# A change to a kernel

A Trainium2 kernel in raw Bass. Each change is traced through the code before it is run; then its result is given, and at the end why.

## The inputs

From the reference program:

~~~python
kernel_name = 'mk_perceiver_d2_seqx_r8_276f8c'
~~~

The reference program's inputs, by name, type and shape:

~~~text
x: float32 [8, 64, 512]
ctx_4096: float32 [8, 1601, 512]
L0_xattn_Wq: float32 [512, 4096]
L0_xattn_bq: float32 [4096]
L0_xattn_Wkv: float32 [512, 2048]
L0_xattn_bkv: float32 [2048]
L0_xattn_Wo: float32 [4096, 512]
L0_xattn_bo: float32 [512]
L0_attn_W_in: float32 [2048, 512]
L0_attn_conv_w: float32 [1024, 4]
L0_attn_conv_b: float32 [1024]
L0_attn_W_x: float32 [64, 1024]
L0_attn_W_dt: float32 [1024, 32]
L0_attn_b_dt: float32 [1024]
L0_attn_A_log: float32 [1024, 16]
L0_attn_D: float32 [1024]
L0_attn_W_out: float32 [512, 1024]
L0_ffn_weight: float32 [512, 512]
L0_ffn_bias: float32 [512]
L1_attn_wq: float32 [512, 512]
L1_attn_wk: float32 [512, 512]
L1_attn_wv: float32 [512, 512]
L1_attn_wo: float32 [512, 512]
L1_ffn_w_gate: float32 [8, 170, 64]
L1_ffn_w_up: float32 [8, 170, 64]
L1_ffn_w_down: float32 [8, 64, 170]
~~~

## The kernel

This version passes the check below. Parts that the changes do not touch are left out, as marked.

~~~python
from contextlib import ExitStack
import numpy as np
import concourse.bass as bass
from concourse import mybir
from concourse.alu_op_type import AluOpType as ALU
F32 = mybir.dt.float32
F32R = mybir.dt.float32r
ACT = mybir.ActivationFunctionType
AX_X = mybir.AxisListType.X
AX_XY = mybir.AxisListType.XY
P = 128
class Scope:
    def __init__(self, nc, name, side=None):
        self.nc, self.name, self.side, self.stack, self.sems = nc, name, side, ExitStack(), []
# ... lines 15 to 22 left out
    def sb(self, name, shape, dt=F32):
        return self.stack.enter_context(self.nc.sbuf_tensor(f"{self.name}_{name}", shape, dt, side=self.side))
    def ps(self, name, shape):
        return self.stack.enter_context(self.nc.psum_tensor(f"{self.name}_{name}", shape, F32))
    def sem(self, name):
        self.sems.append(self.nc.alloc_semaphore(f"{self.name}_{name}"))
        return self.sems[-1]
    def block(self):
        return self.stack.enter_context(self.nc.Block())
def apart(eng, passed):
    eng.sem_inc(passed, 1)
def product(nc, out, left, right, first, last):
    nc.tensor.matmul(out, left[0], right[0], start=first, stop=False)
    nc.tensor.matmul(out, left[0], right[1], start=False, stop=False)
    return nc.tensor.matmul(out, left[1], right[0], start=False, stop=last)
def even_tiles(n, most=512):
    count = -(-n // most)
    step = -(-n // (2 * count)) * 2
# ... lines 41 to 44 left out
        _, _, KC, self.S = ctx_t.shape
        self.SE = self.S + self.S % 2
        self.TILES = even_tiles(self.SE)
        self.raw = scope.sb("raw", [P, 2, KC, self.TILES[0][1]])
# ... lines 49 to 72 left out
        NKV, _, KC, D = wk.shape
# ... lines 74 to 100 left out
        KC = self.wk_hi.shape[2]
# ... lines 102 to 117 left out
        B, NKV, _, GL = o_dram.shape
        G, H = wo.shape[2:]
        self.nc, self.o_dram, self.wo = nc, o_dram, wo
        self.B, self.G, self.H, self.GL, self.NKV = B, G, H, GL, NKV
# ... lines 122 to 184 left out
    def product(self, r, o, w, first, last):
        rs = slice(r * P, (r + 1) * P)
        return product(self.nc, self.banks[r], tuple(t[:, rs] for t in o), w, first, last)
# ... lines 188 to 191 left out
def cross_attention(nc, context, early, output, s_ps, st, wk, wv, ident, q_dram, o_dram):
    B, _, KC, S = context.ctx_t.shape
# ... lines 194 to 196 left out
    NU = NQ // P
# ... lines 198 to 224 left out
    with Scope(nc, "xa") as sc:
# ... lines 226 to 257 left out
        o_full, sum_full, rden_set, on_set, o_free = (
            sc.sem(n) for n in ("o_full", "sum_full", "rden_set", "on_set", "o_free"))
        o_out = output.o_out
        block = sc.block()
# ... lines 262 to 354 left out
            def low(b, j, start=0):
                for p in range(start, NP):
                    pool.wait_ge(hi_set, unit(b, j) * NP + p + 1)
                    nc.gpsimd.tensor_tensor(by_chunk(pt_lo, p), scored(j, p).rearrange("p g q c -> p g c q"),
                                            by_chunk(pt_hi, p).bitcast(F32), ALU.subtract).then_inc(lo_set, 1)
# ... lines 360 to 386 left out
        def _(pe):
# ... lines 388 to 442 left out
            def project(g, rows_of):
                for r in rows_of:
                    output.first_product(pe, g, r)
# ... lines 446 to 507 left out
        def _(act):
# ... lines 509 to 539 left out
            def high(b, j, p):
                act.wait_ge(exp_set, unit(b, j) * NP + p + 1)
                act.wait_ge(o_full, unit(b, j) + 1)
                nc.scalar.activation(by_chunk(pt_hi, p), scored(j, p).rearrange("p g q c -> p g c q"),
                                     ACT.Copy).then_inc(hi_set, 1)
# ... lines 545 to 631 left out
        def _(dve):
# ... lines 633 to 681 left out
            def summed_in_two(b, j, h):
                n = unit(b, j)
                done = (n + 1) // 2 * 2
# ... lines 685 to 694 left out
            def low(b, j, p):
                dve.wait_ge(hi_set, unit(b, j) * NP + p + 1)
                nc.vector.tensor_tensor(by_chunk(pt_lo, p), scored(j, p).rearrange("p g q c -> p g c q"),
                                        by_chunk(pt_hi, p).bitcast(F32), ALU.subtract).then_inc(lo_dve, 1)
# ... lines 699 to 762 left out
class Chain:
    def __init__(self, eng, sem, start=0):
        self.eng, self.sem, self.count = eng, sem, start
    def __call__(self, ins):
        self.count += 1
        ins.then_inc(self.sem, 1)
        self.eng.wait_ge(self.sem, self.count)
def layernorm_transposed(nc, name, x_sb, xt_hi, xt_lo, ident, load=None, prepare=None, arrival=None, first_weights=None,
                         eps=1e-5):
    _, RT, H = x_sb.shape
    KC = H // P
    with Scope(nc, name) as sc:
        xn = sc.sb("xn", [P, RT, H])
# ... lines 776 to 779 left out
        eps_sb = sc.sb("eps", [P, 1])
        t_ps = sc.ps("t_ps", [P, RT, 512])
        first = sc.sb("first", [P, 1])
        own, eps_set, var_set, std_set, rstd_set, xn_set, t_full, hi_set = (
            sc.sem(n) for n in ("own", "eps_set", "var_set", "std_set", "rstd_set", "xn_set", "t_full", "hi_set"))
        block = sc.block()
# ... lines 786 to 790 left out
        def _(sp):
            if load:
                load(sp)
        @block.gpsimd
        def _(pool):
            if prepare:
                prepare(pool)
            if first_weights:
                first_weights.low_half(pool)
        @block.vector
        def _(dve):
            step = Chain(dve, own)
            nc.vector.memset(eps_sb[:, :], eps).then_inc(eps_set, 1)
            def inverse(r):
                dve.wait_ge(std_set, r + 1)
                nc.vector.reciprocal(rstd[:, r:r + 1], std[:, r:r + 1]).then_inc(rstd_set, 1)
                dve.wait_ge(rstd_set, r + 1)
                nc.vector.tensor_scalar(xn[:, r, :], x_sb[:, r, :], mv[:, r, 0:1], rstd[:, r:r + 1],
                                        ALU.subtract, ALU.mult).then_inc(xn_set, 1)
# ... lines 810 to 817 left out
            for r in range(RT if xt_lo is not None else 0):
                dve.wait_ge(hi_set, r + 1)
                nc.vector.tensor_tensor(rows(xt_lo, r), bank(r), rows(xt_hi, r).bitcast(F32), ALU.subtract)
# ... lines 821 to 823 left out
        def _(act):
# ... lines 825 to 829 left out
            for r in range(RT):
                act.wait_ge(t_full, r + 1)
                nc.scalar.activation(rows(xt_hi, r), bank(r), ACT.Copy).then_inc(hi_set, 1)
                if first_weights and r == 0:
                    first_weights.high(act)
        @block.tensor
        def _(pe):
            if arrival:
                pe.wait_ge(arrival.ident_in, 16)
            for r in range(RT):
                pe.wait_ge(xn_set, r + 1)
                for k in range(KC):
# ... lines 842 to 854 stand in the diff
        self.eps_set, self.x_set, self.stats_set, self.var_set, self.std_set, self.rstd_set, self.xn_set, self.turned, \
            self.xt_hi_set, self.xt_lo_set = (
                scope.sem(n) for n in ("eps_set", "x_set", "stats_set", "var_set", "std_set", "rstd_set",
                                       "xn_set", "turned", "xt_hi_set", "xt_lo_set"))
    def rows(self, t, r):
        return t[:, :, r * P:(r + 1) * P]
    def bank(self, r):
        return self.place(r).rearrange("p (k c) -> p k c", k=self.KC)
    def begin(self):
        self.nc.vector.memset(self.eps_sb[:, :], self.eps).then_inc(self.eps_set, 1)
    def statistics(self, dve, r):
        dve.wait_ge(self.x_set, r + 1)
        self.nc.vector.bn_stats(self.stats[:, r, :], self.x_sb[:, r, :]).then_inc(self.stats_set, 1)
        dve.wait_ge(self.stats_set, r + 1)
        self.nc.vector.bn_aggr(self.mv[:, r, :], self.stats[:, r, :]).then_inc(self.var_set, 1)
    def scaled(self, dve, r):
# ... lines 871 to 873 left out
        if r >= self.slots:
            dve.wait_ge(self.turned, r - self.slots + 1)
        self.nc.vector.tensor_scalar(self.xn[:, r % self.slots, :], self.x_sb[:, r, :], self.mv[:, r, 0:1], self.rstd[:, r:r + 1],
                                     ALU.subtract, ALU.mult).then_inc(self.xn_set, 1)
    def low(self, dve, r):
        dve.wait_ge(self.xt_hi_set, r + 1)
        self.nc.vector.tensor_tensor(self.rows(self.xt_lo, r), self.bank(r), self.rows(self.xt_hi, r).bitcast(F32),
                                     ALU.subtract).then_inc(self.xt_lo_set, 1)
    def first_root(self, act):
        act.wait_ge(self.eps_set, 1)
        self.nc.scalar.activation(self.root[:, :], self.eps_sb[:, :], ACT.Sqrt)
    def deviation(self, act, r):
        act.wait_ge(self.var_set, r + 1)
        self.nc.scalar.activation(self.std[:, r:r + 1], self.mv[:, r, 1:2], ACT.Sqrt,
                                  bias=self.eps_sb[:, 0:1]).then_inc(self.std_set, 1)
    def high(self, act, r):
        act.wait_ge(self.turned, r + 1)
        self.nc.scalar.activation(self.rows(self.xt_hi, r), self.bank(r), ACT.Copy).then_inc(self.xt_hi_set, 1)
    def turn(self, pe, r):
        pe.wait_ge(self.xn_set, r + 1)
        for k in range(self.KC):
            ks = slice(k * P, (k + 1) * P)
            end = self.nc.tensor.transpose(self.place(r)[:, ks], self.xn[:, r % self.slots, ks], self.ident[:, :])
        end.then_inc(self.turned, 1)
# ... lines 898 to 901 left out
class Arrival:
    def __init__(self, nc, scope, x, identity, x_sb, ident, ones):
        self.nc, self.x, self.identity, self.x_sb, self.ident, self.ones = nc, x, identity, x_sb, ident, ones
        self.RT = x_sb.shape[1]
        self.x_in, self.ident_in = [scope.sem(f"x_in{r}") for r in range(self.RT)], scope.sem("ident_in")
# ... lines 907 to 913 left out
class FirstWeights:
    def __init__(self, nc, scope, raw, hi, lo, arrived, hi_set, lo_set):
        self.nc, self.arrived, self.hi_set, self.lo_set = nc, arrived, hi_set, lo_set
        KC = raw.shape[1]
        self.parts = [tuple(t[:, h * KC // 2:(h + 1) * KC // 2] for t in (raw, hi, lo)) for h in range(2)]
        self.hi_half, self.lo_half = scope.sem("hi_half"), scope.sem("lo_half")
    def high(self, act):
        act.wait_ge(self.arrived, 16)
        for raw, hi, _ in self.parts:
            self.nc.scalar.activation(hi, raw, ACT.Copy).then_inc(self.hi_half, 1)
        act.sem_inc(self.hi_set, 1)
    def low_half(self, pool):
        raw, hi, lo = self.parts[0]
# ... lines 927 to 929 left out
        raw, hi, lo = self.parts[1]
# ... lines 931 to 933 left out
def queries(nc, x_sb, ident, xt_hi, xt_lo, wq, bq, q_dram, context, early, arrival):
    NKV, _, KC, GD = wq.shape
# ... lines 936 to 938 left out
    R = xt_hi.shape[2]
    with Scope(nc, "q") as sc:
        raw = sc.sb("raw", [P, 2, KC, GD])
# ... lines 942 to 957 left out
        block = sc.block()
        @block.gpsimd
        def _(pool):
            context.split_first(pool)
            early.split(pool)
# ... lines 963 to 1001 left out
        def _(dve):
            def low(n, i):
                dve.wait_ge(w_hi_set, n + 1)
                nc.vector.tensor_tensor(w_lo[:, i], raw[:, i], w_hi[:, i].bitcast(F32),
                                        ALU.subtract).then_inc(w_lo_set, 1)
# ... lines 1007 to 1027 left out
class ProjectionInputs:
    def __init__(self, nc, scope, x_sb, w_in):
        self.nc, self.w_in = nc, w_in
        _, RT, H = x_sb.shape
        KC = H // P
        self.xt_hi, self.xt_lo = (scope.sb(n, [P, KC, RT * P], F32R) for n in ("xt_hi", "xt_lo"))
        self.raw = scope.sb("raw", [P, 2, 2, KC, P])
# ... lines 1035 to 1044 left out
def attention_output(nc, x_sb, ident, output, spare, bo, ahead):
    B, NKV, G, H = output.B, output.NKV, output.G, output.H
    L = output.GL // G
    RT = B * L // P
    LAST = NKV - 1
    with Scope(nc, "wo") as sc:
# ... lines 1051 to 1053 left out
        t_ps = sc.ps("t_ps", [P, RT - 1, 512])
        places = [t_ps[:, r, :] for r in range(RT - 1)] + [spare]
        norm = RowNorm(nc, sc, x_sb, ahead.xt_hi, ahead.xt_lo, ident, lambda r: places[r], slots=2)
        bias_in = sc.sem("bias_in")
        hi_set, lo_set, used, done, bias_set = (sc.sem(n) for n in ("hi_set", "lo_set", "used", "done", "bias_set"))
        block = sc.block()
# ... lines 1060 to 1076 left out
        def _(pool):
            ahead.split(pool)
# ... lines 1079 to 1136 left out
def mamba_project(nc, ahead, w_in, conv_w, conv_b, w_x, u_sb, gate_sb, ssm_sb, B):
    DC, _, _, KC, _ = w_in.shape
    K = conv_w.shape[2]
    N = w_x.shape[2]
    xt_hi, xt_lo, raw = ahead.xt_hi, ahead.xt_lo, ahead.raw
    R = xt_hi.shape[2]
    RT = R // P
    L = R // B
    with Scope(nc, "mp") as sc:
# ... lines 1146 to 1165 left out
        block = sc.block()
# ... lines 1167 to 1176 left out
        def _(pool):
            nc.gpsimd.memset(xpad[:, :, :, 0:K - 1], 0.0).then_inc(pad_set, 1)
            pool.wait_ge(small_in, 48)
            split_on_pool(nc, pool, wx_hi[:, :, :], wx_lo[:, :, :], wx_raw[:, :, :], wx_hi_set, 1).then_inc(wx_set, 1)
        @block.tensor
        def _(pe):
            def ssm(c):
# ... lines 1184 to 1186 left out
                for r in range(RT):
                    rs = slice(r * P, (r + 1) * P)
# ... lines 1189 to 1274 left out
def mamba_parameters(nc, ssm_sb, u_sb, w_dt, b_dt, a_log, d_skip, ident, b_all, c_diag, c_all, dt_sb, dtu, a_sb, dk, work,
                     bc_dram, b_in, c_in, eps=1e-6):
    _, RT, N = ssm_sb.shape
    NS, DC, R = b_all.shape[1], dt_sb.shape[1], dt_sb.shape[2]
    RANK = N - 2 * NS
    HN = NS // len(b_in)
# ... lines 1281 to 1283 left out
        eps_sb = sc.sb("eps", [P, 1])
# ... lines 1285 to 1290 left out
        t_ps = sc.ps("t_ps", [P, 512])
        d_ps = sc.ps("d_ps", [P, 4, 512])
        small_in, own, ms_set, std_set, nrm_set, t_full, bc_set, bc_out, steps_set = (
            sc.sem(n) for n in ("small_in", "own", "ms_set", "std_set", "nrm_set", "t_full", "bc_set", "bc_out", "steps_set"))
        d_full, d_abs, d_read, e_set, ln_set, dt_set, scan_in, a_exp, a_set = (
            sc.sem(n) for n in ("d_full", "d_abs", "d_read", "e_set", "ln_set", "dt_set", "scan_in", "a_exp", "a_set"))
        block = sc.block()
# ... lines 1298 to 1399 left out
def mamba_scan(nc, u_sb, gate_sb, b_all, c_diag, c_all, b_in, c_in, dt_sb, dtu, a_sb, dk, d_bu, h_c, w_out, wo_raw, ident):
    DC, R = dt_sb.shape[1:]
    NS = b_all.shape[1]
    RT = c_diag.shape[2]
    DB, HN, B, L = d_bu.shape[1:]
    NH = NS // HN
    HC = h_c.shape[1]
# ... lines 1407 to 1424 left out
        block = sc.block()
# ... lines 1426 to 1432 left out
        def _(sp):
            sp.dma_start(wo_raw[:, :, :], w_out).then_inc(next_in, 16)
            sp.wait_ge(next_in, 16)
# ... lines 1436 to 1496 left out
            def output(c):
                dve.wait_ge(y_full, NH * (c + 1))
                nc.vector.tensor_tensor(gate_sb[:, c, :], y_ps[:, c % 2, :], gate_sb[:, c, :], ALU.mult).then_inc(y_out, 1)
# ... lines 1500 to 1562 left out
def mamba_output(nc, x_sb, y_sb, raw, following):
    DC, R = y_sb.shape[1:]
    H = raw.shape[2]
    RT = R // P
# ... lines 1567 to 1569 left out
        ps = sc.ps("ps", [P, RT, 512])
        hi_set, lo_set, done = (sc.sem(n) for n in ("hi_set", "lo_set", "done"))
        following.place(sc)
        block = sc.block()
        @block.sync
        def _(sp):
            following.load(sp)
        @block.scalar
        def _(act):
            for c in range(DC):
                nc.scalar.activation(y_hi[:, c, :], y_sb[:, c, :], ACT.Copy).then_inc(hi_set, 1)
                nc.scalar.activation(w_hi[:, c, :], raw[:, c, :], ACT.Copy).then_inc(hi_set, 1)
# ... lines 1582 to 1602 left out
def mamba(nc, x_sb, ident, B, ahead, held, w_in, conv_w, conv_b, w_x, w_dt, b_dt, a_log, d_skip, w_out,
          following):
    RT = x_sb.shape[1]
    H = x_sb.shape[2]
    R = RT * P
    DC = w_in.shape[0]
    NS = a_log.shape[2]
    with Scope(nc, "mamba") as sc:
        u_sb, gate_sb = sc.sb("u", [P, DC, R]), sc.sb("gate", [P, DC, R])
        wo_raw = sc.sb("wo_raw", [P, DC, H])
        with Scope(nc, "mamba_a") as sc1:
# ... lines 1614 to 1620 left out
            a_sb, dk = sc1.sb("a_sb", [P, DC, NS]), sc1.sb("dk", [P, DC])
            bc_dram = nc.dram_tensor("bc_scratch", (2 * NS, R), F32, kind="Internal").ap()
# ... lines 1623 to 1632 left out
class TernaryWeights:
    def __init__(self, nc, scope, w, bias):
        self.nc, self.w, self.bias = nc, w, bias
        KC, H = w.shape[1:]
# ... lines 1637 to 1639 left out
        self.w_in, self.own, self.part_set, self.tot_full = (
            scope.sem(n) for n in ("w_in", "own", "part_set", "tot_full"))
    def place(self, scope):
        self.raw, self.neg, self.tern = (scope.sb(n, list(self.w.shape)) for n in ("raw", "neg", "tern"))
# ... lines 1644 to 1646 left out
        nc, raw, neg, tern, part = self.nc, self.raw, self.neg, self.tern, self.part
        step = Chain(dve, self.own)
        dve.wait_ge(self.w_in, 16)
        step(nc.vector.tensor_scalar(neg[:, :, :], raw[:, :, :], -0.5, None, ALU.is_lt))
        step(nc.vector.scalar_tensor_tensor(out=tern[:, :, :], in0=raw[:, :, :], scalar=0.5, in1=neg[:, :, :],
                                            op0=ALU.is_gt, op1=ALU.subtract))
# ... lines 1653 to 1658 left out
    def totals(self, pe, bank, ones):
        pe.wait_ge(self.part_set, 1)
        self.nc.tensor.matmul(bank[:, 0:2], ones[:, :], self.part[:, :], start=True, stop=True).then_inc(self.tot_full, 1)
# ... lines 1662 to 1668 left out
        step(nc.vector.scalar_tensor_tensor(out=scale[:, :], in0=scale[:, :], scalar=tot[:, 1:2], in1=few[:, :],
                                            op0=ALU.mult, op1=ALU.add))
def ternary_linear(nc, x_sb, xt_hi, xt_lo, weights, ones, load):
    KC, H = weights.w.shape[1:]
    R = xt_hi.shape[2]
    RT = R // P
    with Scope(nc, "tl") as sc:
        tot_ps = sc.ps("tot_ps", [P, 512])
        ps = sc.ps("ps", [P, RT, 512])
        bias_sb = sc.sb("bias", [P, H])
        bias_in, own, done = (sc.sem(n) for n in ("bias_in", "own", "done"))
        block = sc.block()
        @block.sync
        def _(sp):
            bias = weights.bias.rearrange("(a n) -> a n", a=1).broadcast_to([P, H])
            sp.dma_start(bias_sb[:, :], bias).then_inc(bias_in, 16)
            load(sp)
# ... lines 1686 to 1697 left out
        def _(pe):
            weights.totals(pe, tot_ps, ones)
            for r in range(RT):
                rs = slice(r * P, (r + 1) * P)
# ... lines 1702 to 1706 left out
class ContextRows:
    TURNED = 7
    def __init__(self, nc, scope, ctx, ctx_t):
        self.nc, self.ctx, self.ctx_t = nc, ctx, ctx_t
        _, self.S, H = ctx.shape
        KC = ctx_t.shape[2]
# ... lines 1713 to 1750 left out
def context_attention(nc, x_sb, xt, context, ident, norm, load_next):
    S, NC, GROUPS, TILES, turned = context.S, context.NC, context.GROUPS, context.TILES, context.turned
    rows = context.rows
    H = x_sb.shape[2]
    KC, R = xt.shape[1:]
    RT = R // P
    L = P // 2
    NG = len(GROUPS)
    NT = len(TILES)
    NPG = -(-NC // 4)
    NS = 3
# ... lines 1762 to 1776 left out
    with Scope(nc, "ca") as sc:
# ... lines 1778 to 1782 left out
        t_ps = sc.ps("t_ps", [P, NS, 512])
        s_ps = sc.ps("s_ps", [P, NT, 512])
# ... lines 1785 to 1790 left out
        norm.place = lambda r: s_ps[:, 0, :]
        block = sc.block()
# ... lines 1793 to 1797 left out
        def keep(copy, eng, r, i):
            c, b = CHUNKS[i]
            n = r * NCH + i
            eng.wait_ge(t_full, n + 1)
            return copy(turned[:, b, :, c * P:c * P + rows(c)],
                        t_ps[:, n % NS, :].rearrange("p (k n) -> p k n", k=KC)[:, :, 0:rows(c)])
# ... lines 1804 to 1930 left out
        def _(dve):
# ... lines 1932 to 1945 left out
            def residual(r):
                dve.wait_ge(pv_done, (r + 1) * NG)
                dve.wait_ge(rden_set, r + 1)
                nc.vector.scalar_tensor_tensor(out=x_sb[:, r, :], in0=c_ps[:, :], scalar=rden[:, r % 2, :],
                                               in1=x_sb[:, r, :], op0=ALU.mult, op1=ALU.add).then_inc(norm.x_set, 1)
# ... lines 1951 to 1977 left out
class OctonionWeights:
    def __init__(self, nc, scope, given):
        self.nc, self.given = nc, given
        _, _, O = given["w_gate"].shape
        D8 = given["w_down"].shape[2]
        REST_CHUNKS = given["w_rest"].shape[1]
        KC = given["sign_in"].shape[1]
        self.O, self.D8, self.KC, self.MAIN = O, D8, KC, given["w_down"].shape[0]
# ... lines 1986 to 1989 left out
        self.WIDEST = max(self.F, REST_CHUNKS * 8 * D8)
# ... lines 1991 to 1999 left out
            scope.sem(n) for n in ("sign_in_set", "zero_set", "part_set", "tot_full", "own", "own_up",
                                 "own_down", "up_tern", "gate_tern", "late_set", "left_set", "down_tern", "down_set"))
# ... lines 2002 to 2012 left out
    def place(self, scope):
        self.raw = [scope.sb(f"raw{i}", [P, 8, self.O])[:, :, :] for i in range(2)]
# ... lines 2015 to 2028 left out
    def magnitude(self, act, spare, i):
# ... lines 2030 to 2038 left out
    def totals(self, pe, bank, ones):
        pe.wait_ge(self.part_set, 4)
        self.nc.tensor.matmul(bank[:, 0:4], ones[:, :], self.part[:, :], start=True, stop=True).then_inc(self.tot_full, 1)
    def scales(self, dve, bank):
        nc, step = self.nc, Chain(dve, self.own)
# ... lines 2044 to 2046 left out
        step(nc.vector.scalar_tensor_tensor(out=self.scale[:, 2:3], in0=self.tot[:, 3:4], scalar=0.125,
                                            in1=self.tot[:, 2:3], op0=ALU.mult, op1=ALU.add))
# ... lines 2049 to 2051 left out
    def below(self, step, w, spare, at):
        w = w.rearrange("p k o -> p (k o)")
        step(self.nc.vector.tensor_scalar(spare[:, 0:w.shape[1]], w, self.nhalf[:, at:at + 1], None, ALU.is_lt))
    def ternary(self, step, w, spare, at):
        w = w.rearrange("p k o -> p (k o)")
        step(self.nc.vector.scalar_tensor_tensor(out=w, in0=w, scalar=self.half[:, at:at + 1], in1=spare[:, 0:w.shape[1]],
                                                 op0=ALU.is_gt, op1=ALU.subtract))
# ... lines 2059 to 2074 left out
    def spread(self, eng, i):
        for kc in range(self.KC):
            end = self.permuted(eng, self.main(i)[:, kc], self.raw[i][:, :, 0:self.MAIN], self.sign_in[:, kc, :], 2 * kc)
        return end
    def spread_left(self, eng, i):
        for kc in range(self.KC):
            end = self.permuted(eng, self.left(i)[:, kc], self.raw[i][:, :, self.MAIN:self.O], self.sign_in[:, kc, :],
                                2 * kc)
        return end
    def spread_block(self, i, c):
        for kc in range(self.KC):
            end = self.nc.scalar.activation(self.main(i)[:, kc, c], self.raw[i][:, c ^ (2 * kc), 0:self.MAIN], ACT.Copy,
                                            scale=self.sign_in[:, kc, c:c + 1])
        return end
# ... lines 2089 to 2095 left out
def self_attention(nc, x_sb, xt_hi, xt_lo, w_qkv, w_o, rotary, head_mask, causal, ident, ones, B, NH, weights, norm, raw,
                   raw_in):
    RT, H = x_sb.shape[1:]
    KC = H // P
    R = RT * P
    L = R // B
    BR = P // L
    HD = H // NH
    HC = P // HD
    HP = P // L
    HA = HC // 2
    NP = HC // HP
    SCALE = float(HD) ** -0.5
    with Scope(nc, "sa") as top:
        q_t, k_t = (top.sb(n, [P, RT, KC, P]) for n in ("q_t", "k_t"))
        v = top.sb("v", [P, B, H])
        hm, cm = top.sb("hm", [P, HC]), top.sb("cm", [P, L])
        ot_hi, ot_lo = top.sb("ot_hi", [P, KC, R], F32R), top.sb("ot_lo", [P, KC, R], F32R)
        weights.place(top)
        wo_hi, wo_lo = top.sb("wo_hi", [P, KC, H], F32R), top.sb("wo_lo", [P, KC, H], F32R)
        with Scope(nc, "sa1") as sc:
# ... lines 2117 to 2123 stand in the diff
            NS = 3
            s_sb = sc.sb("s_sb", [P, NS, HC, L])
            nmx, sm, rs_ = sc.sb("nmx", [P, 2, HC]), sc.sb("sm", [P, 2, HC]), sc.sb("rs", [P, 2, HC])
            pt = raw[:, 0].rearrange("p k h -> p (k h)")[:, 0:2 * NP * P].rearrange("p (s i c) -> p s i c", s=2, i=NP)
            wo_raw = raw[:, 1]
            p_ps = sc.ps("p_ps", [P, 2, 512])
            rt_ps = sc.ps("rt_ps", [P, 512])
            s_ps = sc.ps("s_ps", [P, 2, 512])
            t_ps = sc.ps("t_ps", [P, 2, 512])
            o_ps = sc.ps("o_ps", [P, KC, P])
            wv_in, small_in, w_hi_set, w_lo_set, p_full, a_set, r_set, zero_set, rt_full, rt_kept, v_act, v_dve = (
                sc.sem(n) for n in ("wv_in", "small_in", "w_hi_set", "w_lo_set", "p_full", "a_set", "r_set",
                                    "zero_set", "rt_full", "rt_kept", "v_act", "v_dve"))
# ... lines 2137 to 2147 stand in the diff
            def w_hi(i, k):
                if i < 2:
                    return later[0][:, i * W + k * H:i * W + (k + 1) * H]
                h = KC // 2
# ... lines 2152 to 2160 left out
            def rows_of(r):
                return slice(r * P, (r + 1) * P)
            def place(copy, b, r):
                for h in range(HP):
                    end = copy(of_heads(v[:, r * BR + b, :], h, h), of_heads(p_ps[:, at[2, r] % 2, :], b, h))
                return end
            @block.sync
            def _(sp):
# ... lines 2169 to 2174 left out
                sp.dma_start(wo_raw, w_o).then_inc(wo_in, 16)
                weights.load(sp)
            @block.gpsimd
            def _(pool):
                def masked(n):
                    r, c = divmod(n, KC)
                    pool.wait_ge(rt_kept, 2 * r + 2)
# ... lines 2182 to 2195 left out
                nc.gpsimd.tensor_tensor(hm_half[:, :], hm[:, 0:HA], hm[:, HA:HC], ALU.add).then_inc(half_set, 1)
                nc.gpsimd.tensor_scalar(cm_half[:, :, :], cm[:, :].unsqueeze(1).broadcast_to([P, HA, L]), 1.0, 1.0,
# ... lines 2198 to 2202 left out
                for n in range(NU):
                    new_rows = (n + 2) % KC == 0
                    if n + 2 < NU and not new_rows:
                        masked(n + 2)
                    weigh(n)
                    if n + 2 < NU and new_rows:
                        masked(n + 2)
                    if 4 <= n < 4 + KC:
                        k = n - 4
# ... lines 2212 to 2217 stand in the diff
                    m = at[i, r]
                    if m >= 2:
                        bi, br = order[m - 2]
                        if bi < 2:
                            pe.wait_ge(r_set, 2 * (2 * br + bi + 1))
                        else:
                            pe.wait_ge(v_act, br + 1)
                            pe.wait_ge(v_dve, br + 1)
                    if r == LAST:
                        pe.wait_ge(norm.xt_lo_set, RT)
                    for k in range(KC):
                        if r == 0:
                            pe.wait_ge(w_lo_set, i * KC + k + 1)
                        end = product(nc, p_ps[:, m % 2, :], (xt_hi[:, k, rows_of(r)], xt_lo[:, k, rows_of(r)]),
                                      (w_hi(i, k), w_lo(i, k)), k == 0, k == KC - 1)
                    end.then_inc(p_full, 1)
                def transposes(i, r):
                    n = 2 * r + i
                    pe.wait_ge(r_set, 2 * n + 2)
                    if n > 0:
                        pe.wait_ge(rt_kept, n)
# ... lines 2239 to 2243 left out
                    end.then_inc(rt_full, 1)
                def scores(n):
                    r, c = divmod(n, KC)
                    pe.wait_ge(kb_set, n + 1)
                    if n >= 1:
                        pe.wait_ge(s_read, n)
# ... lines 2250 to 2256 left out
                def attend(n):
# ... lines 2258 to 2260 left out
                    for i in range(NP):
                        end = nc.tensor.transpose(t_ps[:, n % 2, i * P:(i + 1) * P],
# ... lines 2263 to 2265 left out
                def values(n):
                    r, c = divmod(n, KC)
                    pe.wait_ge(pt_set, n + 1)
                    pe.wait_ge(v_act, r + 1)
                    pe.wait_ge(v_dve, r + 1)
                    if c == 0 and r > 0:
                        pe.wait_ge(o_free, r)
                    for b in range(BR):
                        ls = slice(b * L, (b + 1) * L)
                        for i in range(NP):
                            ds = slice(i * HP * HD, (i + 1) * HP * HD)
                            cs = slice(c * P + i * HP * HD, c * P + (i + 1) * HP * HD)
# ... lines 2278 to 2283 stand in the diff
                transposes(1, 0)
                pe.wait_ge(rt_kept, 2)
                norm.turn(pe, LAST)
                scores(0)
                for n in range(NU + 2):
                    r, c = divmod(n, KC)
                    ahead = n < NU and r + 1 < RT
                    if n + 1 < NU and c < KC - 1:
                        scores(n + 1)
                    if ahead and c == 0:
                        project(0, r + 1)
                        if r == 0:
                            project(2, 0)
                    if ahead and c == 1:
                        project(1, r + 1)
                        transposes(0, r + 1)
                    if ahead and c == 3:
                        project(2, r + 1)
                    if n + 1 < NU and c == KC - 1:
                        scores(n + 1)
                    if 1 <= n <= NU:
                        attend(n - 1)
                    if n >= 2:
# ... lines 2307 to 2315 stand in the diff
                    nc.scalar.activation(w_hi(i, k), from_raw(i, k), ACT.Copy).then_inc(w_hi_set, 1)
                def scaled(i, r):
                    n = 2 * r + i
                    act.wait_ge(p_full, at[i, r] + 1)
                    if n >= 2:
                        act.wait_ge(r_set, 2 * n - 2)
                    nc.scalar.activation(a_sb[:, n % 2, :], p_ps[:, at[i, r] % 2, :], ACT.Copy,
                                         scale=rot[:, 0:1]).then_inc(a_set, 1)
                def keep(i, r):
                    act.wait_ge(rt_full, 2 * r + i + 1)
                    nc.scalar.activation((q_t, k_t)[i][:, r], rt_ps[:, :].rearrange("p (k c) -> p k c", k=KC),
                                         ACT.Copy).then_inc(rt_kept, 1)
                def place_first(r):
                    act.wait_ge(zero_set, 1)
                    act.wait_ge(p_full, at[2, r] + 1)
                    place(lambda out, src: nc.scalar.activation(out, src, ACT.Copy), 0, r).then_inc(v_act, 1)
                def output_high(r):
                    act.wait_ge(o_full, (r + 1) * KC)
                    nc.scalar.activation(ot_hi[:, :, rows_of(r)], o_ps[:, :, :], ACT.Copy).then_inc(ot_hi_set, 1)
# ... lines 2335 to 2348 left out
                for n in range(NU):
# ... lines 2350 to 2356 left out
                    if r + 1 < RT:
                        if c == 0:
                            scaled(0, r + 1)
                            if r == 0:
                                place_first(0)
                        if c == 1:
                            scaled(1, r + 1)
                            keep(0, r + 1)
                        if c == 2:
                            keep(1, r + 1)
                        if c == 3:
                            place_first(r + 1)
                    if c == 1 and r > 0:
                        output_high(r - 1)
# ... lines 2371 to 2380 stand in the diff
                    dve.wait_ge(w_hi_set, i * KC + k + 1)
                    nc.vector.tensor_tensor(w_lo(i, k), from_raw(i, k), w_hi(i, k).bitcast(F32),
                                            ALU.subtract).then_inc(w_lo_set, 1)
                def rotate(i, r):
                    n = 2 * r + i
                    src = p_ps[:, at[i, r] % 2, :].rearrange("p (m e) -> p e m", e=2)
                    a = a_sb[:, n % 2, :].rearrange("p (m e) -> p e m", e=2)
                    out = r_sb[:, n % 2, :].rearrange("p (m e) -> p e m", e=2)
                    dve.wait_ge(a_set, n + 1)
                    if n >= 2:
                        dve.wait_ge(rt_full, n - 1)
                    nc.vector.scalar_tensor_tensor(out=out[:, 0], in0=src[:, 1], scalar=rot[:, 2:3], in1=a[:, 0],
                                                   op0=ALU.mult, op1=ALU.add).then_inc(r_set, 1)
                    nc.vector.scalar_tensor_tensor(out=out[:, 1], in0=src[:, 0], scalar=rot[:, 1:2], in1=a[:, 1],
                                                   op0=ALU.mult, op1=ALU.add).then_inc(r_set, 1)
                def place_second(r):
                    dve.wait_ge(zero_set, 1)
                    dve.wait_ge(p_full, at[2, r] + 1)
                    place(nc.vector.tensor_copy, 1, r).then_inc(v_dve, 1)
                def softmax(n):
# ... lines 2401 to 2406 left out
                    nc.vector.scalar_tensor_tensor(
                        out=t, in0=s_ps[:, :, 0:HA * L], scalar=SCALE,
                        in1=cm_half[:, :, :].rearrange("p h l -> p (h l)").unsqueeze(1).broadcast_to([P, 2, HA * L]),
                        op0=ALU.mult, op1=ALU.add).then_inc(s_read, 1)
                    dve.wait_ge(s_read, n + 1)
                    nc.vector.tensor_reduce(nmx[:, n % 2, :], s_sb[:, n % NS], AX_X, ALU.max, negate=True).then_inc(d_set, 1)
                def inverse(n):
                    dve.wait_ge(e_set, n + 1)
                    if n >= 2:
                        dve.wait_ge(p_set, n - 1)
                    nc.vector.reciprocal(rs_[:, n % 2, :], sm[:, n % 2, :]).then_inc(inv_set, 1)
                def keep(n):
                    dve.wait_ge(t_full, n + 1)
                    if n >= 2:
                        dve.wait_ge(o_full, n - 1)
                    nc.vector.tensor_copy(pt[:, n % 2].rearrange("p i c -> p (i c)"), t_ps[:, n % 2, :]).then_inc(pt_set, 1)
                def output_low(r):
# ... lines 2424 to 2429 stand in the diff
                dve.wait_ge(small_in, 48)
                rotate(0, 0)
                norm.statistics(dve, LAST)
                rotate(1, 0)
                norm.scaled(dve, LAST)
                softmax(0)
# ... lines 2436 to 2450 stand in the diff
                                place_second(0)
                        if c == 1:
# ... lines 2453 to 2530 stand in the diff
    R = RT * P
    with Scope(nc, "fo") as sc:
        g_sb, h_sb = sc.sb("g_sb", [P, 2, R]), sc.sb("h_sb", [P, 2, R])
        h_hi, h_lo = sc.sb("h_hi", [P, 2, R], F32R), sc.sb("h_lo", [P, 2, R], F32R)
        spare = sc.sb("spare", [P, weights.WIDEST])
        tern_d = sc.sb("tern_d", [P, FC, 8, weights.D8], F32R)
        gu_ps = sc.ps("gu_ps", [P, 4, 512])
        ps = sc.ps("ps", [P, RT, 512])
        gu_full, g_set, u_read, h_hi_set, h_lo_set, used, done = (
            sc.sem(n) for n in ("gu_full", "g_set", "u_read", "h_hi_set", "h_lo_set", "used", "done"))
        block = sc.block()
        @block.gpsimd
        def _(pool):
            weights.spread_down(nc.gpsimd, pool, tern_d)
        @block.tensor
        def _(pe):
            def down(c):
# ... lines 2548 to 2550 left out
                for r in range(RT):
                    rs = slice(r * P, (r + 1) * P)
# ... lines 2553 to 2555 left out
                    if c == FC - 1:
                        end.then_inc(done, 1)
# ... lines 2558 to 2579 left out
        def _(act):
            def high(c):
                w = width(c)
                act.wait_ge(u_read, c + 1)
                if c >= 2:
                    act.wait_ge(used, c - 1)
                nc.scalar.activation(h_hi[0:w, c % 2, :], h_sb[0:w, c % 2, :], ACT.Copy).then_inc(h_hi_set, 1)
            for c in range(4, 8):
                weights.spread_block(0, c).then_inc(weights.late_set, 1)
# ... lines 2589 to 2599 left out
        def _(dve):
# ... lines 2601 to 2606 left out
            def low(c):
                w = width(c)
                dve.wait_ge(h_hi_set, c + 1)
                nc.vector.tensor_tensor(h_lo[0:w, c % 2, :], h_sb[0:w, c % 2, :], h_hi[0:w, c % 2, :].bitcast(F32),
                                        ALU.subtract).then_inc(h_lo_set, 1)
# ... lines 2612 to 2630 left out
    step = np.arange(P) % L
# ... lines 2632 to 2647 left out
def perceiver(nc, x, ctx, ctx_t, identity, xa, ma, fl, sa, of, out):
    B = ctx.shape[0]
    _, RT, H = x.shape
    R = RT * P
    NKV = xa["wk"].shape[0]
    GL = xa["wq"].shape[3] * (R // B) // P
    q_dram = nc.dram_tensor("q_scratch", (B, NKV, P, GL), F32, kind="Internal").ap()
    o_dram = nc.dram_tensor("o_scratch", (B, NKV, P, GL), F32, kind="Internal").ap()
    with Scope(nc, "all") as sc:
        x_sb, ident, ones = sc.sb("x", [P, RT, H]), sc.sb("ident", [P, P]), sc.sb("ones", [P, P])
        x_out = sc.sem("x_out")
        arrival = Arrival(nc, sc, x, identity, x_sb, ident, ones)
        def normalised(name, stage, plain=True, load=None):
            with Scope(nc, name) as s:
                xt_hi, xt_lo = s.sb("xt_hi", [P, H // P, R], F32R), s.sb("xt_lo", [P, H // P, R], F32R)
# ... lines 2663 to 2666 left out
        with Scope(nc, "ctx") as s:
            context, early = Context(nc, s, ctx_t), EarlyWeights(nc, s, xa["wk"], xa["wv"], xa["bk"], xa["bv"], q_dram)
            output = OutputProjection(nc, s, context, early, o_dram, xa["wo"])
# ... lines 2670 to 2672 left out
            with Scope(nc, "xs") as s_xs:
                s_ps = s_xs.ps("s_ps", [P, 3, 512])
# ... lines 2675 to 2680 left out
        with Scope(nc, "fl") as s:
            ternary = TernaryWeights(nc, s, fl["w"], fl["bias"])
            mamba(nc, x_sb, ident, B, ahead, held, **ma, following=ternary)
            with Scope(nc, "n4") as s4:
                xt_hi, xt_lo = s4.sb("xt_hi", [P, H // P, R], F32R), s4.sb("xt_lo", [P, H // P, R], F32R)
# ... lines 2686 to 2688 left out
                with Scope(nc, "n3") as s3:
                    rows = ContextRows(nc, s3, ctx, ctx_t)
                    def load(groups):
                        def begin(sp):
                            for g in groups:
                                rows.load(sp, 0, g)
# ... lines 2695 to 2708 left out
            def _(sp):
                sp.dma_start(out, x_sb[:, :, :]).then_inc(x_out, 16)
                sp.wait_ge(x_out, 16)
def kernel(**inputs):
# ... lines 2713 to 2721 left out
    B, L, H = i["x"].shape
    S = i["ctx_4096"].shape[1]
# ... lines 2724 to 2797 left out
~~~

## The check

Each version is built for the chip and then run in the instruction-level simulator with its race detector on. The run must end, and the outputs must be finite and agree with the reference within bounds. A version can fail by a data race, a semaphore race, a deadlock, NaN or inf, wrong values, a read of memory that it has not written, or a refusal by the build. The simulator fills memory that was never written with NaN and refuses most reads of bytes that still belong to an earlier tile.

## Change 1, to the kernel above

~~~diff
--- before.py
+++ after.py
@@ -842,13 +842,13 @@
                     end = nc.tensor.transpose(t_ps[:, r, k * P:(k + 1) * P], xn[:, r, k * P:(k + 1) * P], ident[:, :])
                 end.then_inc(t_full, 1)
 class RowNorm:
-    def __init__(self, nc, scope, x_sb, xt_hi, xt_lo, ident, place=None, slots=None, eps=1e-5):
+    def __init__(self, nc, scope, x_sb, xt_hi, xt_lo, ident, place=None, slots=None, xn=None, eps=1e-5):
         self.nc, self.x_sb, self.xt_hi, self.xt_lo, self.ident, self.place, self.eps = (
             nc, x_sb, xt_hi, xt_lo, ident, place, eps)
         _, RT, H = x_sb.shape
         self.RT, self.KC = RT, H // P
         self.slots = slots or RT
-        self.xn = scope.sb("xn", [P, self.slots, H])
+        self.xn = scope.sb("xn", [P, self.slots, H]) if xn is None else xn
         self.stats, self.mv = scope.sb("stats", [P, RT, 6]), scope.sb("mv", [P, RT, 2])
         self.std, self.rstd = scope.sb("std", [P, RT]), scope.sb("rstd", [P, RT])
         self.eps_sb, self.root = scope.sb("eps", [P, 1]), scope.sb("root", [P, 1])
@@ -2117,7 +2117,9 @@
             W = KC * H
             later = [t[:, :] for t in weights.tern]
             wv_lo = sc.sb("wv_lo", [P, KC, H], F32R)
-            a_sb, r_sb = sc.sb("a_sb", [P, 2, H]), sc.sb("r_sb", [P, 2, H])
+            turning = sc.sb("turning", [P, 4, H])
+            a_sb, r_sb = turning[:, 0:2], turning[:, 2:4]
+            spare = turning.rearrange("p i h -> p (i h)")
             rot = sc.sb("rot", [P, 3])
             kb = sc.sb("kb", [P, 2, BR, HA, L])
             hm_half, cm_half = sc.sb("hm_half", [P, HA]), sc.sb("cm_half", [P, HA, L])
@@ -2137,11 +2139,17 @@
             half_set, kb_set, s_full, s_read, d_set, e_set, inv_set, p_set, t_full, pt_set, o_full, ot_hi_set, o_free = (
                 sc.sem(n) for n in ("half_set", "kb_set", "s_full", "s_read", "d_set", "e_set", "inv_set", "p_set",
                                     "t_full", "pt_set", "o_full", "ot_hi_set", "o_free"))
+            out_full = sc.sem("out_full")
             wo_in, wo_hi_set, wo_lo_set = sc.sem("wo_in"), sc.sem("wo_hi_set"), sc.sem("wo_lo_set")
             block = sc.block()
             LAST = RT - 1
             NU = RT * KC
             norm.place = lambda r: rt_ps[:, :]
+            out_ps = [rt_ps[:, :], p_ps[:, 0, :], p_ps[:, 1, :], rt_ps[:, :]]
+            turn_ps = [s_ps[:, 0, :], s_ps[:, 1, :], p_ps[:, 0, :], t_ps[:, 0, :]]
+            total_ps = s_ps[:, 0, HA * L:]
+            norm_out = RowNorm(nc, sc, x_sb, xt_hi, xt_lo, ident, lambda r: turn_ps[r], xn=wo_raw)
+            MARKS = NU // 2
             order = [(0, 0), (1, 0), (0, 1), (2, 0), (1, 1), (2, 1)]
             order += [(i, r) for r in range(2, RT) for i in range(3)]
             at = {u: m for m, u in enumerate(order)}
@@ -2212,6 +2220,10 @@
                         pool.wait_ge(wo_hi_set, k + 1)
                         nc.gpsimd.tensor_tensor(wo_lo[:, k, :], wo_raw[:, k, :], wo_hi[:, k, :].bitcast(F32),
                                                 ALU.subtract).then_inc(wo_lo_set, 1)
+                pool.wait_ge(weights.sign_in_set, 48)
+                pool.wait_ge(weights.up_tern, 1)
+                weights.spread(nc.gpsimd, 1)
+                weights.spread_left(nc.gpsimd, 1)
             @block.tensor
             def _(pe):
                 def project(i, r):
@@ -2278,6 +2290,22 @@
                             end = nc.tensor.matmul(o_ps[ds, c, ls], v[:, r * BR + b, cs], pt[:, n % 2, i, ls],
                                                    start=True, stop=True, tile_position=(0, i * HP * HD))
                     end.then_inc(o_full, 1)
+                def output(r):
+                    pe.wait_ge(o_free, r + 1)
+                    pe.wait_ge(wo_lo_set, KC)
+                    if r == 0:
+                        pe.wait_ge(rt_kept, 2 * RT)
+                    elif r == 1:
+                        pe.wait_ge(r_set, 4 * RT)
+                    elif r == 2:
+                        pe.wait_ge(v_act, RT)
+                        pe.wait_ge(v_dve, RT)
+                    else:
+                        pe.wait_ge(norm_out.x_set, 1)
+                    for k in range(KC):
+                        end = product(nc, out_ps[r], (ot_hi[:, k, rows_of(r)], ot_lo[:, k, rows_of(r)]),
+                                      (wo_hi[:, k, :], wo_lo[:, k, :]), k == 0, k == KC - 1)
+                    end.then_inc(out_full, 1)
                 project(0, 0)
                 project(1, 0)
                 transposes(0, 0)
@@ -2307,9 +2335,16 @@
                         values(n - 2)
                     if ahead and c == 2:
                         transposes(1, r + 1)
+                    if n == NU - KC:
+                        weights.totals(pe, total_ps, ones)
+                    if NU - KC <= n < NU - 1:
+                        output(n - NU + KC)
                     if n == NU:
-                        pe.wait_ge(s_read, NU)
-                        weights.totals(pe, s_ps[:, 0, :], ones)
+                        norm_out.turn(pe, 0)
+                norm_out.turn(pe, 1)
+                norm_out.turn(pe, 2)
+                output(LAST)
+                norm_out.turn(pe, LAST)
             @block.scalar
             def _(act):
                 def high(i, k):
@@ -2371,10 +2406,24 @@
                     if 3 <= n < 3 + KC:
                         act.wait_ge(wo_in, 16)
                         nc.scalar.activation(wo_hi[:, n - 3, :], wo_raw[:, n - 3, :], ACT.Copy).then_inc(wo_hi_set, 1)
-                    if NU - 5 <= n < NU - 1:
+                    if MARKS <= n < MARKS + 4:
                         act.wait_ge(wo_lo_set, KC)
-                        weights.magnitude(act, wo_raw.rearrange("p k h -> p (k h)"), n - NU + 5)
+                        weights.magnitude(act, wo_raw.rearrange("p k h -> p (k h)"), n - MARKS)
+                norm_out.first_root(act)
+                norm_out.deviation(act, 0)
+                norm_out.deviation(act, 1)
+                act.wait_ge(weights.sign_in_set, 48)
+                act.wait_ge(weights.gate_tern, 1)
+                weights.spread_block(0, 0)
+                norm_out.deviation(act, 2)
+                norm_out.high(act, 0)
                 output_high(LAST)
+                norm_out.high(act, 1)
+                norm_out.high(act, 2)
+                for c in range(1, 4):
+                    weights.spread_block(0, c)
+                norm_out.deviation(act, LAST)
+                norm_out.high(act, LAST)
             @block.vector
             def _(dve):
                 def low(i, k):
@@ -2424,6 +2473,12 @@
                     dve.wait_ge(ot_hi_set, r + 1)
                     nc.vector.tensor_tensor(ot_lo[:, :, rows_of(r)], o_ps[:, :, :],
                                             ot_hi[:, :, rows_of(r)].bitcast(F32), ALU.subtract).then_inc(o_free, 1)
+                step = Chain(dve, weights.own_up)
+                def residual(r):
+                    dve.wait_ge(out_full, r + 1)
+                    nc.vector.tensor_tensor(x_sb[:, r, :], out_ps[r], x_sb[:, r, :], ALU.add).then_inc(norm_out.x_set, 1)
+                    norm_out.statistics(dve, r)
+                norm_out.begin()
                 for i in range(2):
                     for k in range(KC):
                         low(i, k)
@@ -2436,15 +2491,19 @@
                 for k in range(KC):
                     low(2, k)
                 norm.low(dve, LAST)
-                for n in range(NU + 1):
+                for n in range(NU):
                     r, c = divmod(n, KC)
                     if n + 1 < NU:
                         softmax(n + 1)
-                    if n < NU:
-                        inverse(n)
+                    if n == NU - 1:
+                        weights.below(step, weights.raw[0], spare, 0)
+                        residual(1)
+                        weights.ternary(step, weights.raw[0], spare, 0)
+                        dve.sem_inc(weights.gate_tern, 1)
+                    inverse(n)
                     if n >= 1:
                         keep(n - 1)
-                    if n < NU and r + 1 < RT:
+                    if r + 1 < RT:
                         if c == 0:
                             rotate(0, r + 1)
                             if r == 0:
@@ -2453,78 +2512,27 @@
                             rotate(1, r + 1)
                         if c == 3:
                             place_second(r + 1)
-                    if c == 1 and 0 < r < RT:
+                    if c == 1 and r > 0:
                         output_low(r - 1)
+                    if n == NU - 3:
+                        weights.scales(dve, total_ps)
+                        dve.wait_ge(rt_full, 2 * RT)
+                        weights.below(step, weights.raw[1], spare, 1)
+                    if n == NU - 2:
+                        weights.ternary(step, weights.raw[1], spare, 1)
+                        dve.sem_inc(weights.up_tern, 1)
+                        residual(0)
+                residual(2)
+                norm_out.scaled(dve, 0)
+                keep(NU - 1)
+                norm_out.scaled(dve, 1)
+                norm_out.scaled(dve, 2)
                 output_low(LAST)
-                weights.scales(dve, s_ps[:, 0, :])
-        with Scope(nc, "sa3") as sc:
-            t_ps = sc.ps("t_ps", [P, RT, 512])
-            ps = sc.ps("ps", [P, RT, 512])
-            spare = sc.sb("spare", [P, weights.WIDEST])
-            done = sc.sem("done")
-            norm = RowNorm(nc, sc, x_sb, xt_hi, xt_lo, ident, lambda r: t_ps[:, r, :])
-            block = sc.block()
-            @block.gpsimd
-            def _(pool):
-                pool.wait_ge(weights.sign_in_set, 48)
-                pool.wait_ge(weights.up_tern, 1)
-                weights.spread(nc.gpsimd, 1)
-                weights.spread_left(nc.gpsimd, 1)
-            @block.tensor
-            def _(pe):
-                def project(r):
-                    rs = slice(r * P, (r + 1) * P)
-                    for k in range(KC):
-                        end = product(nc, ps[:, r, :], (ot_hi[:, k, rs], ot_lo[:, k, rs]),
-                                      (wo_hi[:, k, :], wo_lo[:, k, :]), k == 0, k == KC - 1)
-                    end.then_inc(done, 1)
-                for r in range(RT):
-                    project(r)
-                    if r == RT - 2:
-                        norm.turn(pe, 0)
-                for r in range(1, RT):
-                    norm.turn(pe, r)
-            @block.scalar
-            def _(act):
-                norm.first_root(act)
-                act.wait_ge(weights.sign_in_set, 48)
-                norm.deviation(act, 0)
-                act.wait_ge(weights.gate_tern, 1)
-                weights.spread_block(0, 0)
-                norm.deviation(act, 1)
-                weights.spread_block(0, 1)
-                norm.high(act, 0)
-                norm.deviation(act, 2)
-                weights.spread_block(0, 2)
-                norm.deviation(act, 3)
-                for r in range(1, RT):
-                    norm.high(act, r)
-                weights.spread_block(0, 3)
-            @block.vector
-            def _(dve):
-                step = Chain(dve, weights.own_up)
-                def residual(r):
-                    dve.wait_ge(done, r + 1)
-                    nc.vector.tensor_tensor(x_sb[:, r, :], ps[:, r, :], x_sb[:, r, :], ALU.add).then_inc(norm.x_set, 1)
-                    norm.statistics(dve, r)
-                norm.begin()
-                weights.below(step, weights.raw[1], spare, 1)
-                weights.ternary(step, weights.raw[1], spare, 1)
-                dve.sem_inc(weights.up_tern, 1)
-                weights.below(step, weights.raw[0], spare, 0)
-                residual(0)
-                weights.ternary(step, weights.raw[0], spare, 0)
-                dve.sem_inc(weights.gate_tern, 1)
-                norm.scaled(dve, 0)
-                residual(1)
-                norm.scaled(dve, 1)
-                residual(2)
-                norm.low(dve, 0)
-                norm.scaled(dve, 2)
-                residual(3)
-                norm.scaled(dve, 3)
-                for r in range(1, RT):
-                    norm.low(dve, r)
+                for r in range(LAST):
+                    norm_out.low(dve, r)
+                residual(LAST)
+                norm_out.scaled(dve, LAST)
+                norm_out.low(dve, LAST)
 def octonion_ffn(nc, x_sb, xt_hi, xt_lo, weights):
     RT, H = x_sb.shape[1:]
     KC, FC, width, scale = weights.KC, weights.FC, weights.width, weights.scale
~~~

### Trace

1. The hunks, in order.
   - `RowNorm` takes an optional `xn` tile.
   - `a_sb` and `r_sb` become slices of `turning` [P,4,H]; `spare` is its flat view.
   - New `out_full`, `out_ps`, `turn_ps`, `total_ps = s_ps[:, 0, HA * L:]`, `norm_out` (xn = `wo_raw`) and `MARKS`.
   - Pool gets the two spreads from "sa3".
   - PE gets `output(r)`; `totals` moves to n == NU-KC and loses `pe.wait_ge(s_read, NU)`; the turns follow.
   - ACT runs `magnitude` from n = MARKS, then the norm tail.
   - DVE gets `residual`, `scales`, `below`, `ternary` inside its loop, then the norm tail. Block "sa3" is removed.

2. Sizes. `out_ps` lists four rows, so RT = 4 and LAST = 3. A 512-wide bank split as `(k c)` gives KC = 4, H = 512, NU = 16, MARKS = 8. With L = 64, HP = 2 and `t_ps[:, n % 2, :]` copied whole into `pt` of NP*P, NP = 4, HC = 8, HA = 4, HA*L = 256. `total_ps` is therefore columns 256 to 511 of the first `s_ps` bank, and softmax reads columns 0 to 255 of both banks.

3. Does `xn` on `wo_raw` fit and come free? Four slots of 512 match [P,KC,H]. Its earlier users include the `wo_hi` copy, Pool's `wo_lo`, and ACT `magnitude` at n = 8..11. `part_set` 4 lets PE run `totals`, whose `tot_full` DVE awaits in `scales` before `scaled(0)`. With the four magnitudes counted by `part_set` (their body is left out), the overwrite is ordered.

4. Is `spare` wide enough and free? `magnitude` already used the 2048-wide `wo_raw` as scratch for these weights, and `spare` is also 2048 wide; the exact width is left out. DVE does `dve.wait_ge(rt_full, 2 * RT)` before `below`, so PE has finished reading `r_sb`; `a_sb` was last read by DVE in `rotate(1, 3)`. The second `below` follows the first `ternary` through `step`.

5. Do the `out_ps` banks clear in time? Row 0 waits `rt_kept` 8, the last `keep`. Row 1 waits `r_set` 16: bank 0 of `p_ps` was last held by projection m = 10, (1,3), whose two rotates are counts 15 and 16; m = 8, a value projection, was awaited inside `project` for m = 10. Row 2 waits `v_act` and `v_dve` 4, covering m = 11 in bank 1. Row 3 waits `x_set` 1, after `residual(0)` read `rt_ps`. All four close.

6. Do the `turn_ps` banks clear? `turn(0)` waits `xn_set` 1, which DVE sets after softmax(15) and `scales`, so both `s_ps` banks are free. `turn(2)` into `p_ps` bank 0 follows `residual(1)`. `turn(3)` into `t_ps` bank 0 follows keep(14). The rewrite of `xt_hi` waits `turned`, behind every projection on PE, and the Trainium skill states that matmuls complete in program order.

7. Is there a deadlock? PE n = 12 needs `part_set` 4 from ACT n = 11; ACT n = 8 needs `wo_lo_set` 4 from Pool n = 7. At n = 14 `output(2)` needs `o_free` 3 from DVE n = 13, which needs values(11) at PE n = 13. DVE n = 15 needs `out_full` 2 (PE n = 13), then keep(14) needs attend(14) at PE n = 15. PE n = 16 `turn(0)` needs `scaled(0)`, which needs `residual(2)` (`out_full` 3, PE n = 14) and ACT `deviation(0)`. values(15) at n = 17 needs keep(15), issued after `scaled(0)`. `output(3)` needs output_low(3), which needs `output_high(LAST)`, after `turn(0)` and values(15). No cycle appears.

8. Do the spreads overwrite projection weights? `later` is `weights.tern`. `up_tern` comes at DVE n = 14, after place_second(3) waited for `p_full` 12, the last projection. Ordered.

9. Is `totals` ordered with softmax's reads of its bank? At PE n = 12, c = 0, the order is scores(13), attend(11), values(10), `totals`. scores(13) waits `s_read` 13, which covers softmax(0..12). It then lets DVE, at loop n = 12, run softmax(13), reading `in0=s_ps[:, :, 0:HA * L]`, bank 0 included. `totals` waits only `part_set` 4, from ACT n = 11; values(10) waits `pt_set` 11, set by keep(10) at DVE n = 11, before softmax(13). No printed wait places softmax(13) before `totals`, and softmax(13) only waits for scores(13). The matmul writes columns 256..259 of bank 0, all quadrants, while DVE may read columns 0..255 of it. In its old place at n == NU, behind the removed `pe.wait_ge(s_read, NU)`, `totals` came after these reads.

10. Do disjoint columns make this safe? The Trainium skill's PSUM page says a TensorE write and a VectorE read of one bank and quadrant collide even at disjoint columns, with wrong reads. The bytes themselves do not overlap, so the finding depends on bank-level checking, which the stated failure list names.

11. The reverse pair: at DVE n = 13, `scales(dve, total_ps)` reads bank 0 after softmax(14). softmax(14) raises `s_read` to 15, which frees scores(15) at PE n = 14. Between lie attend(12), values(11), `output(1)` and their waits (`p_set` 13, `pt_set` 12, `o_free` 2 and `r_set` 16 among them), none of which follows `scales`. So scores(15) writes bank 0 with nothing ordering it against that read. The pair is a second instance.

12. Accumulation bits: `totals` with `start=True` clears the bits of bank 0, but scores(13) is already issued and complete before it, so no open group is visible there. Scores' flags are left out.

13. Weighing: the rows, norm tail, scratch reuse and wait graph close. The two unordered same-bank pairs on `s_ps` bank 0, PE `totals` against softmax(13) and `scales` against scores(15), do not. If the detector works per bank, a PSUM bank conflict is expected; if it compares bytes only, the version would pass. The forecast is the conflict, with real doubt.

Verdict before the run: it fails with a data race (chance of passing: 45 in 100).

### Result

The version failed with a data race.

~~~text
PsumBankConflict: PSUM bank conflict (core 0): PE WRITE(sa1_s_ps) and the earlier DVE READ(sa1_s_ps) both use PSUM bank 3, partitions 0-31, and nothing orders them: the earlier instruction is DVE instruction #1890 and engine PE is only synchronized with DVE instructions through #1887.
Prior Instruction I-31394 : DVE TensorScalarPtr wait:S[sa1_t_full]>=11 out=[dt.float32@sa1_s_sb_set+512:[[1536, 128], [1, 512]]] in=[dt.float32@sa1_s_ps_set:[[1024, 128], [512, 2], [1, 256]], 0.25, dt.float32@sa1_cm_half_set:[[256, 128], [0, 2], [1, 256]]] op0=AluOpType.mult reverse0=False op1=AluOpType.add reverse1=False apply_transpose=False is_tensor_scalar_addr=False is_scalar_tensor_tensor=True is_tensor_tensor_scan=False negate_second_output=False  update:S[sa1_s_read]++1
Current Instruction I-30714 :  PE Matmult wait:S[of_part_set]>=4 out=[dt.float32@sa1_s_ps_set+256:[[1024, 128], [1, 4]]] in=[dt.float32@of_part_set:[[4, 128], [1, 4]], dt.float32@all_ones_set:[[128, 128], [1, 128]]] start_tensor_calc=True stop_tensor_calc=True tile_size=(128, 128) tile_position=(0, 0)  update:S[of_tot_full]++1
~~~

## Trying a fix

Step 9 found it: `totals` (`sa1_s_ps_set+256`) is the current PE write, and softmax(13), the prior DVE read waiting `sa1_t_full` 11, is #1890, beyond #1887. Its pair and step 11's both need closing. Bank 1 of `p_ps` is idle after `v_act` and `v_dve` 4; `scales` must precede output_low(2), whose `o_free` 3 admits `output(2)`.

~~~diff
--- before.py
+++ after.py
@@ -2148,5 +2148,5 @@
             out_ps = [rt_ps[:, :], p_ps[:, 0, :], p_ps[:, 1, :], rt_ps[:, :]]
             turn_ps = [s_ps[:, 0, :], s_ps[:, 1, :], p_ps[:, 0, :], t_ps[:, 0, :]]
-            total_ps = s_ps[:, 0, HA * L:]
+            total_ps = p_ps[:, 1, :]
             norm_out = RowNorm(nc, sc, x_sb, xt_hi, xt_lo, ident, lambda r: turn_ps[r], xn=wo_raw)
             MARKS = NU // 2
@@ -2337,4 +2337,6 @@
                         transposes(1, r + 1)
                     if n == NU - KC:
+                        pe.wait_ge(v_act, RT)
+                        pe.wait_ge(v_dve, RT)
                         weights.totals(pe, total_ps, ones)
                     if NU - KC <= n < NU - 1:
@@ -2513,8 +2515,9 @@
                         if c == 3:
                             place_second(r + 1)
+                    if n == NU - 3:
+                        weights.scales(dve, total_ps)
                     if c == 1 and r > 0:
                         output_low(r - 1)
                     if n == NU - 3:
-                        weights.scales(dve, total_ps)
                         dve.wait_ge(rt_full, 2 * RT)
                         weights.below(step, weights.raw[1], spare, 1)
~~~

The totals leave the score banks. Both copies of projection m = 11 end before `totals`, and `scales` ends before `o_free` 3 lets `output(2)` rewrite the bank. The new waits need only ACT and DVE n = 11, and `scales` needs only PE n = 12, so no cycle should arise. The remaining risk is a fault in the norm tail, or in the left-out bodies of `scales` and `magnitude`, that the first stop hid. Chance of passing: 80 in 100.

The patched version passed the check.

The run confirms that the reported pair is gone and that no further fault stopped the check; the patched version was not run on a chip. The patch cures the fault. `totals` keeps its early place but gives up the score bank, and output_low(2) now queues behind `scales`. No run tested moving `scales` alone. The `v_act` and `v_dve` waits in `output(2)` now repeat those before `totals`.

## Why change 1 failed

The deciding rule is in the message and in the PSUM page of the Trainium skill: two engines on one bank and quadrant must be ordered, even at disjoint columns. Before the change, totals at n == NU and `scales` after the loop protected these lines. On a chip an overlap raises PSUM_COLLISION and can spoil the reads (not run).

The trace in hindsight. The forecast was right, and step 9 decided it. One phrase there is false: "softmax(13) only waits for scores(13)"; the message shows that softmax(13) also waits for `t_full` >= 11, which does not order it against `totals`. Step 10 is false where it says that the stated failure list names bank-level checking: the list names a data race and says nothing of banks. Step 13's doubt about "bytes only" is settled by the message: the checker reports a shared bank and partition group.

Step 11's pair, `scales` against scores(15), was not reported, so no run confirms it. The patched version lacks it, since `scales` reads bank 1 of `p_ps`.

Step 3 on `magnitude` and step 4 on the width of `spare` rested on left-out lines; the patched version keeps both reuses and passes.

To carry over. When a PSUM result moves into unused columns of a bank that other work still uses, or to an earlier place in the program, check that the new write and its read are each ordered against every access that another engine makes to that bank in the same quadrants.
